# A change to a kernel

A Trainium2 kernel in raw Bass. Each change is traced through the code before it is run; then its result is given, and at the end why.

## The inputs

From the reference program:

~~~python
kernel_name = 'mk_decoder_postln_d4_seqx_r8_a9c818'
~~~

The reference program's inputs, by name, type and shape:

~~~text
x: float32 [16, 64, 128]
ctx_1024: float32 [16, 64, 128]
mask_BxSx1_ff1: float32 [16, 64, 1]
mask_BxS2_bk0: bool [16, 64]
mask_SxS2_bk1: bool [64, 64]
mask_Bx1xSxS2_ik1: int32 [16, 1, 64, 64]
L0_attn_Wq_w: float32 [128, 128]
L0_attn_Wq_b: float32 [128]
L0_attn_Wk_w: float32 [128, 128]
L0_attn_Wk_b: float32 [128]
L0_attn_Wv_w: float32 [128, 128]
L0_attn_Wv_b: float32 [128]
L0_attn_Wo_w: float32 [128, 128]
L0_attn_Wo_b: float32 [128]
L0_attn_Ww_w: float32 [16, 128]
L0_attn_Ww_b: float32 [16]
L0_attn_Wr_w: float32 [16, 128]
L0_attn_Wr_b: float32 [16]
L0_xattn_WQ: float32 [128, 128]
L0_xattn_bQ: float32 [128]
L0_xattn_WK: float32 [128, 128]
L0_xattn_bK: float32 [128]
L0_xattn_WV: float32 [128, 128]
L0_xattn_bV: float32 [128]
L0_xattn_WO: float32 [128, 128]
L0_xattn_bO: float32 [128]
L0_ffn_wqkv: float32 [2, 128, 1536]
L0_ffn_q_scale: float32 [2, 64]
L0_ffn_k_scale: float32 [2, 64]
L0_ffn_wo: float32 [2, 512, 128]
L0_ffn_ln_g: float32 [2, 128]
L0_ffn_ln_b: float32 [2, 128]
L0_ffn_w1: float32 [2, 128, 682]
L0_ffn_b1: float32 [2, 682]
L0_ffn_w2: float32 [2, 341, 128]
L0_ffn_b2: float32 [2, 128]
L1_attn_W_qkv: float32 [384, 128]
L1_xattn_Wq: float32 [128, 128]
L1_xattn_bq: float32 [128]
L1_xattn_Wk: float32 [128, 128]
L1_xattn_bk: float32 [128]
L1_xattn_Wv: float32 [128, 128]
L1_xattn_bv: float32 [128]
L1_xattn_Wo: float32 [128, 128]
L1_xattn_bo: float32 [128]
L1_ffn_scores: float32 [512, 8]
L1_ffn_expert_weights: float32 [512, 2]
L1_ffn_top_experts: int32 [512, 2]
L1_ffn_w1: float32 [128, 1024]
L1_ffn_w2: float32 [1024, 128]
L2_attn_W_in: float32 [128, 128]
L2_attn_b_in: float32 [128]
L2_attn_W_out: float32 [128, 128]
L2_attn_b_out: float32 [128]
L2_attn_decay: float32 []
L2_attn_mix: float32 []
L2_xattn_Wqkv: float32 [128, 384]
L2_xattn_bqkv: float32 [384]
L2_xattn_Wo: float32 [128, 128]
L2_xattn_bo: float32 [128]
L2_ffn_w_router: float32 [16, 128]
L2_ffn_gate_up_proj: float32 [16, 128, 512]
L2_ffn_down_proj: float32 [16, 256, 128]
L2_ffn_w_gate: float32 [256, 128]
L2_ffn_w_up: float32 [256, 128]
L2_ffn_w_down: float32 [128, 256]
L3_attn_W_q: float32 [128, 128]
L3_attn_W_k: float32 [128, 128]
L3_attn_W_v: float32 [128, 128]
L3_attn_W_o: float32 [128, 128]
L3_attn_b_o: float32 [128]
L3_attn_rel_emb: float32 [511, 8]
L3_xattn_Wq: float32 [128, 128]
L3_xattn_Wk: float32 [128, 128]
L3_xattn_Wv: float32 [128, 128]
L3_xattn_Wo: float32 [128, 128]
L3_ffn_Wg: float32 [8, 128]
L3_ffn_W1: float32 [8, 128, 512]
L3_ffn_b1: float32 [8, 512]
L3_ffn_W2: float32 [8, 512, 128]
L3_ffn_b2: float32 [8, 128]
~~~

## The kernel

This version passes the check below. Parts that the changes do not touch are left out, as marked.

~~~python
from contextlib import ExitStack
import numpy as np
import concourse.bass as bass
from concourse import mybir
ALU = mybir.AluOpType
ACT = mybir.ActivationFunctionType
F32 = mybir.dt.float32
I32 = mybir.dt.int32
U8 = mybir.dt.uint8
BF16 = mybir.dt.bfloat16
AX = mybir.AxisListType
P = 128
B, S = 16, 64
# ... lines 14 to 16 left out
NT = HALF // P
MT = 2 * NT
# ... lines 19 to 25 left out
ATT = ["x0", "a1", "x1", "x2", "a3", "x3"]
# ... lines 27 to 49 left out
class Tally:
    def __init__(self):
        self.count = {}
    def __call__(self, sem, n=1):
        self.count[id(sem)] = self.count.get(id(sem), 0) + n
# ... lines 55 to 63 stand in the diff
GAP = 0.4
CONTEXT_EARLY = 1.3
TAIL_PACE = 0.6
CHUNK_PACE = 0.35
SHIFT = {("dve", "kv"): 0.1, ("act", "project"): 0.1, ("dve", "scores"): 0.15, ("dve", "values"): 0.3,
         ("dve", "residual"): 0.15, ("dve", "finish"): -0.4,
         ("act", "kv"): 0.05, ("act", "scores"): 0.6, ("act", "turn"): 0.15, ("act", "fold"): 0.1,
         ("act", "finish"): 0.05, ("pool", "project"): -0.3, ("pool", "scores"): 0.35, ("pool", "residual"): 0.25}
def chain_order(stages, engine):
    plan, ready, busy = [], [0.0] * MT, 0.0
    for k, name in enumerate(stages):
# ... lines 75 to 82 left out
        subs = 2 if name == "x2" else 1
        pace = subs if name in ATT else TAIL_PACE
        start = busy - pace if name in ATT else -pace
        for t in range(MT):
            start = max(ready[t], start + pace)
            for s_ in range(subs):
                for step, after in steps.items():
# ... lines 90 to 95 stand in the diff
        if name in ATT:
            busy = start + pace + steps["values"] - ATT_STEPS["values"]
    for _, _, u, name, step in sorted(plan):
        subs = 2 if name == "x2" else 1
# ... lines 100 to 102 left out
        for lag, step in enumerate(steps):
# ... lines 104 to 145 left out
        for step, ns in queue.items():
# ... lines 147 to 162 left out
        n, start, step = min(picks, key=lambda p: p[1])
# ... lines 164 to 177 left out
def decoder(nc, small, early, xperm, xtok, ctxT, mrow, mcol, mtok, pad_rows, att_rows, ik_rows, exw,
# ... lines 179 to 182 left out
    RAWS, VS_WIDE, VS_NARROW = 3, 6, 4
# ... lines 184 to 186 left out
    with ExitStack() as ctx:
        def sb(name, shape, dt=F32):
            return ctx.enter_context(nc.sbuf_tensor(name, shape, dt))
        def sem(name):
            return ctx.enter_context(nc.semaphore(name))
# ... lines 192 to 194 left out
        X = sb("X", [P, MT, P])
        X1 = sb("X1", [P, MT, P])
        XB = sb("XB", [P, MT, P])
        XT = sb("XT", [P, TOK])
# ... lines 199 to 213 stand in the diff
        relp = sb("relp", [P, 8, S])
        bqm = sb("bqm", [P, 6, 2])
# ... lines 216 to 221 left out
        m_tok = sb("m_tok", [P, MT])
# ... lines 223 to 226 left out
        ew = sb("ew", [P, NT])
# ... lines 228 to 236 left out
        QM = sb("QM", [P, 4, 2, 2, S])
# ... lines 238 to 240 left out
        zero = sb("zero", [P, P])
# ... lines 242 to 249 left out
        def w(name, a=0, b=None):
            o, n = at[name]
            return W[:, o + a:o + (n if b is None else b)]
# ... lines 253 to 269 left out
        before = PM[:, :, :, :].rearrange("p a b q -> p (a b q)")[:, 0:(BLOCKS + 1) * NE2].rearrange("p (j e) -> p j e", e=NE2)
# ... lines 271 to 302 left out
        bank = [ctx.enter_context(nc.psum_tensor(f"bank{i}", [P, 512], F32)) for i in range(8)]
        first_in, rest_in, masks_in, f0_in, f1_in, g_in, e2_in, e3_in = (sem(n) for n in (
            "first_in", "rest_in", "masks_in", "f0_in", "f1_in", "g_in", "e2_in", "e3_in"))
        rel_stored = [sem(f"rel_stored{i}") for i in range(2)]
        rel_back = [sem(f"rel_back{i}") for i in range(4)]
        out_sent = sem("out_sent")
        dve_link, act_link, pool_link = sem("dve_link"), sem("act_link"), sem("pool_link")
        pool_init, init_dve, mixed_ready, mixed_full, quad_ready, masked = (sem(n) for n in (
            "pool_init", "init_dve", "mixed_ready", "mixed_full", "quad_ready", "masked"))
        proj_full, qT_full, state_full, mix_full = (sem(n) for n in ("proj_full", "qT_full", "state_full", "mix_full"))
        qT_ready, ot_stored, sq_ready, rn0_ready = (sem(n) for n in (
# ... lines 314 to 329 stand in the diff
         ua_full, down_full, again_full) = (sem(n) for n in (
             "fq_full", "fk_full", "tq_full", "tk_full", "f_scored", "f_turned", "v2_full", "valued2", "out_full", "restored", "normed", "ug_full", "ua_full", "down_full", "again_full"))
        (q_squared, q_raw, k_squared, k_raw, rn_ready, qm_ready, kt_ready, f_exped, pm_ready, v2_ready, ot_ready,
         h2_ready, act_ready, yf_ready) = (sem(n) for n in (
             "q_squared", "q_raw", "k_squared", "k_raw", "rn_ready", "qm_ready", "kt_ready", "f_exped", "pm_ready",
             "v2_ready", "ot_ready", "h2_ready", "act_ready", "yf_ready"))
        (q_summed, ss_ready, q_rotated, k_rotated, zr_ready, f_capped, f_mx, sum_ready, x1_ready, hn_ready,
         h_ready, again_used) = (sem(n) for n in (
             "q_summed", "ss_ready", "q_rotated", "k_rotated", "zr_ready", "f_capped", "f_mx",
             "sum_ready", "x1_ready", "hn_ready", "h_ready", "again_used"))
        zk_ready, f_centered, pn_ready = (sem(n) for n in ("zk_ready", "f_centered", "pn_ready"))
        logit_full, choice_full, rank_full, gate_mid, up_mid, xe_full, h_turned, block_full = (sem(n) for n in (
            "logit_full", "choice_full", "rank_full", "gate_mid", "up_mid", "xe_full", "h_turned", "block_full"))
        score_ready, choice_ready, silu_ready, xe_ready, hT_ready, xs_ready = (sem(n) for n in (
            "score_ready", "choice_ready", "silu_ready", "xe_ready", "hT_ready", "xs_ready"))
        lg_ready, one_ready, slot_ready, mid_ready, block_ready = (sem(n) for n in (
            "lg_ready", "one_ready", "slot_ready", "mid_ready", "block_ready"))
        scattered, y_stored, gathered = sem("scattered"), sem("y_stored"), sem("gathered")
        xg_in = [sem(f"xg_in{i}") for i in range(2)]
        b2_full, h3_full, o3_full = (sem(n) for n in ("b2_full", "h3_full", "o3_full"))
        h3_ready = sem("h3_ready")
        gap_ready, acc_ready, o3_used = (sem(n) for n in ("gap_ready", "acc_ready", "o3_used"))
# ... lines 352 to 360 left out
        WIDE = [a for a in ATT if a != "x2"]
# ... lines 362 to 371 left out
            return pairs[:, 0:4, (u % 4) * P:(u % 4 + 1) * P]
        def q_slot(name, t):
# ... lines 374 to 383 stand in the diff
        block = ctx.enter_context(nc.Block())
        @block.sync
        def _(sp):
            sp.dma_start(W[:, 0:n_first], small[:, 0:n_first]).then_inc(first_in, 16)
            sp.dma_start(XP, xperm).then_inc(first_in, 16)
            sp.dma_start(W[:, n_first:], small[:, n_first:]).then_inc(rest_in, 16)
            sp.dma_start(cap[:, 0], mrow).then_inc(masks_in, 16)
            sp.dma_start(m_col[:, :], mcol).then_inc(masks_in, 16)
            sp.dma_start(m_pad[:, :, :], pad_rows).then_inc(masks_in, 16)
            sp.dma_start(m_att[:, :], att_rows).then_inc(masks_in, 16)
            sp.dma_start(m_ik[:, :, :], ik_rows).then_inc(masks_in, 16)
            sp.dma_start(m_tok[:, :], mtok).then_inc(masks_in, 16)
            sp.dma_start(X[:, :, :], xtok).then_inc(masks_in, 16)
            sp.dma_start(CT[:, :], ctxT).then_inc(masks_in, 16)
            sp.dma_start(ew2[:, :, :], exw[:, 0:NT, :]).then_inc(masks_in, 16)
            a1, a2 = eat["f1.wqkv"][0], eat["g.w1"][0]
            sp.wait_ge(ot_stored, 8)
# ... lines 401 to 407 stand in the diff
                sp.dma_start(e2_w[:, e:e + 4, 0:2 * NF2], gup[e:e + 4].rearrange("e p n -> p e n")).then_inc(e2_in, 16)
                for c in range(2):
                    sp.dma_start(e2_w[:, e:e + 4, 2 * NF2 + c * P:2 * NF2 + (c + 1) * P],
                                 down[e:e + 4, c * P:(c + 1) * P, :].rearrange("e p n -> p e n")).then_inc(e2_in, 16)
            sp.wait_ge(scattered, 16 * MT)
            for i, (a, b) in enumerate(BATCHES):
                rows = pr[:, :, :, :, :].rearrange("p z i b k -> p (z i) (b k)")
                home = rows[:, a:b, :] if b <= 16 else sm[:, 0:2, :].rearrange("p z (i n) -> p (z i) n", n=P)[:, a - 16:b - 16, :]
                sp.dma_start(home, slots_x[a * P:b * P, :].rearrange("(i p) n -> p i n", p=P)).then_inc(xg_in[min(i, 1)], 16)
            for j in range(BLOCKS):
                sp.wait_ge(block_ready, j + 1)
                sp.dma_start(slots_y[j * P:(j + 1) * P, :], YB[j]).then_inc(y_stored, 16)
            sp.wait_ge(block_full, BLOCKS)
            for e in range(0, NE3, 4):
                sp.dma_start(w1_w[:, e:e + 4, :], e3w1[e:e + 4].rearrange("e p n -> p e n")).then_inc(e3_in, 16)
# ... lines 423 to 425 left out
            for t in range(MT):
                for b in (2 * t, 2 * t + 1):
                    sp.wait_ge(rel_ready, b + 1)
                    sp.dma_start(scratch.ap()[b].rearrange("(p n) -> p n", n=512),
                                 G[:, b % 4, :]).then_inc(rel_stored[b % 2], 16)
                for b in (2 * t, 2 * t + 1):
                    sp.wait_ge(rel_stored[b % 2], 16 * (t + 1))
                    if b >= 4:
                        sp.wait_ge(rel_added, 2 * (t - 1))
                    for c in range(2):
                        skew = bass.AP(tensor=scratch, offset=b * P * 512 + c * S * 512 + S - 1,
                                       ap=[[511, S], [1, 512]])
                        sp.dma_start(RB[b % 4][c * S:(c + 1) * S, :], skew).then_inc(rel_back[b % 4], 16)
# ... lines 439 to 443 left out
        def _(pe):
            due = Tally()
            hold = {}
            def fill(b, used_by):
                if b in hold:
                    pe.wait_ge(*hold[b])
                hold[b] = (used_by, due(used_by))
                return bank[b]
            mm = pe.matmul
            ident = w("ident")
# ... lines 454 to 482 left out
            def chain(*stages):
                at_ = {}
                for name, step, u, t, s_ in chain_order(stages, "pe"):
                    a = att.get(name)
                    if a:
                        wide = a["heads"] == 16
                        V, blk = values_of(name, t)
                        src = CT if a["ctx"] else XT
# ... lines 491 to 528 left out
                    if step == "project" and s_ == 0:
                        pe.wait_ge(xt_ready, at_["x", t])
                        mm(fill(4, q_split)[:, 0:P], w(f"{name}.q") if wide else mixed[:, 1, :], tile(XT, t), start=True,
                           stop=True).then_inc(q_full, 1)
                        at_["q", t] = due.now(q_split)
                    if step == "rel":
                        pe.wait_ge(q_split, at_["q", t])
                        for b in range(2):
                            mm(fill(6 + b, rel_ready)[:, :], Q[:, q2 + b, :, :].rearrange("p c q -> p (c q)"),
                               relp[:, :, :].rearrange("p h k -> p (h k)"), start=True, stop=True).then_inc(rel_full, 1)
                    if step == "scores":
                        pe.wait_ge(q_split, at_["q", t])
                        pe.wait_ge(k_split, at_["k", u])
                        freed = {None: centered, "rel": rel_added}.get(a["mask"], capped)
                        ps = [fill(r, freed) for r in range(2)]
                        for b in range(2):
                            for r in range(2):
# ... lines 546 to 549 left out
                                if b == 1:
                                    last.then_inc(scored, 1)
                    if step == "turn":
                        pe.wait_ge(exped, due(exped, 2))
                        for h in range(2):
                            ps = fill(2 + h, pt_ready)
                            for p in range(4):
                                last = pe.transpose(tile(ps, p), pr[:, u % 2, 4 * h + p, :, :].rearrange(
                                    "p b k -> p (b k)"), ident)
                            last.then_inc(turned, 1)
                        at_["p", u] = due.now(pt_ready)
                    if step == "values":
# ... lines 562 to 583 stand in the diff
                        x_to_features(X, t, 5, said, x_turned)
                        at_["x", t] = due.now(said)
            def gelu_chunk(c, x_at):
                if c == 0:
                    pe.wait_ge(g_in, 16)
                    pe.wait_ge(xt_ready, x_at)
                if c < 8:
                    mm(fill(2 + c % 2, chunk_ready)[:, :], early_w("g.w1", c * P, (c + 1) * P), half(XT, 0),
# ... lines 592 to 599 left out
            def first_ffn():
                for step, l, t, n in local["pe"]:
                    h = HT[:, 2 * t:2 * t + 2, :].rearrange("p b k -> p (b k)")
                    b_ = LOCAL_BANK[step]
                    if step in ("q", "k"):
                        i = 0 if step == "q" else 1
                        pe.wait_ge(f0_in if l == 0 else f1_in, 16)
                        pe.wait_ge(ht_ready, n + 1)
# ... lines 608 to 695 left out
            def top1_ffn():
# ... lines 697 to 710 left out
                def turn(j):
# ... lines 712 to 738 left out
            def top2_ffn():
# ... lines 740 to 763 left out
                for hh in range(2):
                    pe.wait_ge(choice_ready, hh + 1)
                    ps = fill(hh, acc_ready)
                    for t in range(NT):
                        last = mm(tile(ps, t), tile(gT, NT * hh + t), w("e3.b2")[0:NE3, :], start=True, stop=True)
                    last.then_inc(b2_full, 1)
                for i in range(1, len(TOP2) + 1):
# ... lines 771 to 777 stand in the diff
            chain("f1", "a1", "x1", "g", "gelu", "ema", "x2")
            top1_ffn()
            chain("top1", "a3", "x3")
            top2_ffn()
        @block.scalar
        def _(act):
            due = Tally()
            def inverse_roots(dst, src):
                act.activation(src, src, ACT.Ln).then_inc(act_link, 1)
# ... lines 787 to 790 left out
            for step, g in lagged(MIX0, 8):
# ... lines 792 to 798 left out
                if step == "state":
                    act.wait_ge(qT_full, g + 1)
                    act.copy(QTp[:, j, :], bank[2][:, 0:P]).then_inc(qT_ready, 1)
# ... lines 802 to 805 left out
            def shifted_out(t, b):
                act.wait_ge(x_turned, due(x_turned))
                src = bank[b][:, 0:P].rearrange("p (b k) -> p b k", b=2)
                act.copy(HT[0:S, 2 * t:2 * t + 2, :], src[0:S])
                act.copy(HT[S:P, 2 * t:2 * t + 2, 1:S], src[S:P, :, 0:S - 1]).then_inc(ht_ready, 1)
            def chain(*stages):
                for name, step, u, t, s_ in chain_order(stages, "act"):
# ... lines 813 to 819 left out
                    if step == "inner":
                        act.wait_ge(inner_full, due(inner_full))
                        act.activation(tile(G[:, 0, :], t % 4), bank[4][:, 0:P], ACT.Relu, bias=w("ema.bin")).then_inc(inner_ready, 1)
                    if step == "kv":
                        act.wait_ge(k_full, due(k_full))
# ... lines 825 to 829 left out
                        last.then_inc(k_split, 1)
                    if step == "project" and s_ == 0:
                        act.wait_ge(q_full, due(q_full))
# ... lines 833 to 836 left out
                        last.then_inc(q_split, 1)
                    if step == "rel":
                        for b in (2 * t, 2 * t + 1):
                            act.wait_ge(rel_full, b + 1)
                            if b >= 4:
                                act.wait_ge(rel_stored[b % 2], 16 * ((b - 4) // 2 + 1))
                            act.copy(G[:, b % 4, :], bank[6 + b % 2][:, :]).then_inc(rel_ready, 1)
                    if step == "scores":
                        ready = centered if a["mask"] is None else pcentered
                        for b in range(2):
                            act.wait_ge(ready, due(ready))
                            act.activation(pr[:, u % 2, 4 * b:4 * b + 4, :, :].rearrange("p g b k -> p b g k"),
                                           sm[:, 2 * (u % 2) + b, :].rearrange("p (b g k) -> p b g k", b=2, g=4),
                                           ACT.Exp, scale=a["scale"]).then_inc(exped, 1)
                    if step == "turn":
                        for h in range(2):
# ... lines 853 to 858 stand in the diff
                    if step == "finish":
                        if name == "x0":
                            shifted_out(t, 5)
                        else:
# ... lines 863 to 869 stand in the diff
                        act.preload_act_table_set("natural_log_exp_and_others")
                    if step in ("rn", "ex", "ug"):
                        exps = step != "ug"
                    if step == "q":
# ... lines 874 to 879 left out
                        act.copy(RAW[:, n % RAWS, 0, :], bank[LOCAL_BANK["q"][0]][:, :]).then_inc(q_raw, 1)
                    if step == "k":
# ... lines 882 to 887 left out
                        act.copy(RAW[:, n % RAWS, 1, :], bank[LOCAL_BANK["k"][0]][:, :]).then_inc(k_raw, 1)
# ... lines 889 to 891 left out
                    if step == "v":
# ... lines 893 to 895 left out
                        act.copy(VS[:, t % 4, :], bank[LOCAL_BANK["v"][0]][:, :]).then_inc(v2_ready, 1)
                    if step == "tq":
                        if n >= 2:
                            act.wait_ge(f_scored, n - 1)
# ... lines 900 to 996 left out
            act.wait_ge(zeroed, 1)
# ... lines 998 to 1004 left out
        def _(dve):
            due = Tally()
            def link(ins):
                ins.then_inc(dve_link, 1)
                dve.wait_ge(dve_link, due(dve_link))
            tt, ts, stt = dve.tensor_tensor, dve.tensor_scalar, dve.scalar_tensor_tensor
            def turned_weights():
# ... lines 1012 to 1019 left out
            def rel_rows():
                tt(relp[:, :, :], bc(w("rel"), [P, 8, S], 1), bc(w("pair16"), [P, 8, S], 2), ALU.mult)
            def rotary(l):
                for i, (table, scale) in enumerate((("cosq", "qs"), ("sinq", "qsr"), ("cosk", "ks"), ("sink", "ksr"))):
                    tt(rot[:, l, i, :], w(table), w(f"f{l}.{scale}"), ALU.mult)
            def token_shift():
# ... lines 1026 to 1031 stand in the diff
                link(ts(fade[:, :, :], fade[:, :, :], w("decay"), None, ALU.mult))
                ts(omix[:, :], w("mix"), -1.0, 1.0, ALU.mult, ALU.add).then_inc(init_dve, 1)
            def mask_x0():
                dve.wait_ge(masks_in, 16 * 9)
                c0 = cap[:, 0]
                link(tt(c0, c0, bc(m_col[:, :], [P, MB, S], 2), ALU.mult))
# ... lines 1038 to 1040 left out
            def mask_x2():
# ... lines 1042 to 1044 left out
                ts(c1, c1, -1e9 / att["x2"]["scale"], None, ALU.add).then_inc(masked, 1)
# ... lines 1046 to 1048 left out
            def rank_tables():
                link(dve.memset(ones[:, :], 1.0))
                dve.tensor_tensor_scan(tri[:, :], ones[:, :], w("ident"), 0.0, ALU.mult, ALU.add)
                dve.tensor_tensor_scan(steps24[:, :], ones[:, 0:BLOCKS + 1], ones[:, 0:BLOCKS + 1], 0.0, ALU.mult, ALU.add)
# ... lines 1053 to 1059 stand in the diff
                j = g % 2
                if step == "project":
                    if g >= 2:
                        dve.wait_ge(rn0_ready, g - 1)
# ... lines 1064 to 1067 left out
                    link(dve.tensor_reduce(SS[:, j, :], SQ[:, j, :].rearrange("p (h d) -> p h d", d=8), AX.X,
                                           ALU.add))
                    ts(SS[:, j, :], SS[:, j, :], 1e-24, None, ALU.max).then_inc(ss0_ready, 1)
                if step == "scale":
# ... lines 1072 to 1081 left out
                    tt(VW[:, j, :].rearrange("p (h d) -> p h d", d=8),
                       Z[:, j, 256:384].rearrange("p (h d) -> p h d", d=8),
                       bc(SG[:, j, 0:16], [P, 16, 8], 2), ALU.mult).then_inc(vw_ready, 1)
                if step == "state":
                    if g >= 2:
                        dve.wait_ge(mix_full, g - 1)
                    for h in range(2):
                        dve.wait_ge(state_full, 2 * g + h + 1)
                        tt(AM[:, j, 4 * h:4 * h + 4, :], bank[4 + h][:, :].rearrange("p (s n) -> p s n", s=4),
                           bc(w("blocks"), [P, 4, P], 1), ALU.mult).then_inc(am_ready, 1)
# ... lines 1092 to 1104 left out
            dve.wait_ge(init_dve, 1)
# ... lines 1106 to 1109 left out
            def finish(src, t):
                dve.wait_ge(rstd_ready, due(rstd_ready))
                ts(X[:, t, :], src, mv[:, t % 4, 0:1], rstd[:, t % 4, :], ALU.subtract, ALU.mult).then_inc(x_ready, 1)
                norm_at[t % 4] = due(x_ready)
            def own_norm_done(t):
                if t % 4 in norm_at:
# ... lines 1116 to 1122 stand in the diff
                    if a:
                        wide = a["heads"] == 16
                        n = 16 if wide else 8
                        d = n // 2
                        V, blk = values_of(name, t)
                    if step == "mix":
                        dve.wait_ge(xt_ready, xt_at[t])
# ... lines 1130 to 1132 left out
                        stt(y[:, :, 1:S], x[:, :, 0:S - 1], omix[:, :], y[:, :, 1:S], ALU.mult, ALU.add).then_inc(inp_ready, 1)
                    if step == "inner":
                        dve.wait_ge(inner_ready, due(inner_ready))
                        dve.tensor_tensor_scan(tile(G[:, 1, :], t % 4), fade[:, :, :].rearrange("p b k -> p (b k)"),
                                               tile(G[:, 0, :], t % 4), 0.0, ALU.mult, ALU.add).then_inc(ema_ready, 1)
                    if step in ("project", "back") and name in BIASED and s_ == 0:
# ... lines 1139 to 1149 stand in the diff
                        if u == 0 and a["mask"] in CAPS:
                            dve.wait_ge(masked, a["mask"] + 1)
                        for b in range(2):
                            slot = 2 * (u % 2) + b
                            dve.wait_ge(scored, due(scored))
                            sc = bank[b][:, :].rearrange("p (h k) -> p h k", h=8)
                            dst = sm[:, slot, :].rearrange("p (h k) -> p h k", h=8)
                            top = mx[:, slot, :]
                            if a["mask"] is None:
                                link(dve.tensor_reduce(top, sc, AX.X, ALU.max))
                                tt(dst, sc, bc(top, [P, 8, S], 2), ALU.subtract).then_inc(centered, 1)
                                continue
                            if a["mask"] == "rel":
# ... lines 1163 to 1168 left out
                                link(tt(dst, dst, bc(w("causal"), [P, 8, S], 1), ALU.min))
                            else:
                                four = lambda v: v.rearrange("p (b g) k -> p b g k", b=2)
                                tt(four(dst), four(sc), bc(CAPS[a["mask"]][:, 2 * t:2 * t + 2, :], [P, 2, 4, S], 2),
                                   ALU.min).then_inc(capped, 1)
                                dve.wait_ge(capped, due(capped))
# ... lines 1175 to 1193 stand in the diff
                            stats(X[:, t, :], t)
                            continue
                        out_ = res[:, t % 4, :]
# ... lines 1197 to 1210 stand in the diff
                        stats(out_, t)
                    if step == "finish":
                        finish(X[:, t, :] if name == "gelu" and t >= NT else res[:, t % 4, :], t)
                        if name != "x0":
                            xt_at[t] = due(xt_ready)
# ... lines 1216 to 1409 left out
        def _(pool):
            due = Tally()
            def link(ins):
                ins.then_inc(pool_link, 1)
                pool.wait_ge(pool_link, due(pool_link))
# ... lines 1415 to 1431 stand in the diff
                if step == "scale":
                    pool.wait_ge(vw_ready, g + 1)
                    if g >= 2:
                        pool.wait_ge(state_full, 2 * g - 2)
                    tt(VJ[:, j, :, :], bc(VW[:, j, :], [P, 8, P], 1), bc(w("seq_of"), [P, 8, P], 2),
                       ALU.mult).then_inc(vj_ready, 1)
            pool.wait_ge(rest_in, 16)
            pool.wait_ge(masks_in, 16 * 9)
            def rstds(t):
# ... lines 1441 to 1450 stand in the diff
                    if step in ("project", "back") and name in BIASED and s_ == 0:
                        if t in at_:
                            pool.wait_ge(x_ready, at_[t])
                        if name == "top1":
                            pool.wait_ge(gathered, 16 * MT)
                        if name == "x0":
                            link(ts(XB[:, t, :], w("x0.bo"), m_tok[:, t:t + 1], None, ALU.mult))
                            tt(XB[:, t, :], X[:, t, :], XB[:, t, :], ALU.add).then_inc(xb_ready, 1)
                        else:
                            b = w("Abo") if name == "a0" else w("ema.bout") if name == "ema" else X1[:, t, :] if name == "top1" else w(
                                f"{name}.bo")
                            tt(XB[:, t, :], X[:, t, :], b, ALU.add).then_inc(xb_ready if name in ATT else xtail_ready, 1)
                    if step == "scores" and att[name]["mask"] is not None:
                        for b in range(2):
# ... lines 1465 to 1467 left out
                            tt(v, v, bc(mx[:, slot, :], [P, 8, S], 2), ALU.subtract).then_inc(pcentered, 1)
                    if step == "residual":
                        rstds(t)
# ... lines 1471 to 1478 stand in the diff
                        pool.wait_ge(k_rotated, n + 1)
                        zk = RAW[:, n % RAWS, 1, :].rearrange("p (h d) -> p h d", d=S)
                        tt(zk, zk, bc(rn[:, t, 8:16], [P, 8, S], 2), ALU.mult).then_inc(zk_ready, 1)
                    if step == "ce":
                        pool.wait_ge(f_mx, n + 1)
                        v = sm[:, t % 2, :].rearrange("p (h k) -> p h k", h=8)
                        tt(v, v, bc(mx[:, t % 2, :], [P, 8, S], 2), ALU.subtract).then_inc(f_centered, 1)
                    if step == "pn":
                        pool.wait_ge(sum_ready, n + 1)
                        v = PR(t).rearrange("p (g k) -> p g k", g=8)
# ... lines 1489 to 1499 stand in the diff
            pool.wait_ge(e2_in, 16 * 13)
            for t in range(MT):
# ... lines 1502 to 1508 stand in the diff
                                        bass.IndirectOffsetOnAxis(ap=slot[:, t:t + 1], axis=0)).then_inc(gathered, 16)
            chain("top1", "a3", "x3")
# ... lines 1511 to 1552 left out
def kernel(**inputs):
# ... lines 1554 to 1563 left out
    weights = {
# ... lines 1565 to 1572 left out
    for a, (q, k, v, o, bq, bk, bv, bo) in weights.items():
# ... lines 1574 to 1576 left out
    fill = np.zeros(3 * P - HID, np.float32)
# ... lines 1578 to 1588 left out
    parts.update({
# ... lines 1590 to 1595 left out
        "rel": np.tile(i["L3_attn_rel_emb"][0:S].T, (16, 1)),
# ... lines 1597 to 1601 left out
    ew = i["L1_ffn_expert_weights"]
# ... lines 1603 to 1625 left out
~~~

## The check

Each version is built for the chip and then run in the instruction-level simulator with its race detector on. The run must end, and the outputs must be finite and agree with the reference within bounds. A version can fail by a data race, a semaphore race, a deadlock, NaN or inf, wrong values, a read of memory that it has not written, or a refusal by the build. The simulator fills memory that was never written with NaN and refuses most reads of bytes that still belong to an earlier tile.

## Change 1, to the kernel above

~~~diff
--- before.py
+++ after.py
@@ -55,9 +55,9 @@
         return self.count[id(sem)]
     def now(self, sem):
         return self.count.get(id(sem), 0)
-ATT_STEPS = {"kv": 0, "project": 0.3, "scores": 1.1, "turn": 2.5, "values": 3.7, "fold": 4.9, "residual": 5.4,
+ATT_STEPS = {"kv": 0, "weights": 1.05, "project": 0.3, "scores": 1.1, "turn": 2.5, "values": 3.7, "fold": 4.9, "residual": 5.4,
              "finish": 6.65}
-REL_STEPS = {"kv": 2.0, "project": 0.3, "rel": 1.15, "scores": 4.1, "turn": 5.5, "values": 6.7, "fold": 7.9,
+REL_STEPS = {"kv": 2.0, "weights": 3.0, "project": 0.3, "rel": 1.15, "scores": 4.1, "turn": 5.5, "values": 6.7, "fold": 7.9,
              "residual": 8.4, "finish": 9.65}
 TAIL_STEPS = {"back": 0.35, "residual": 0.35, "finish": 1.6}
 EMA_STEPS = {"mix": 0, "inner": 0.8, "back": 1.9, "residual": 1.9, "finish": 3.15}
@@ -90,6 +90,8 @@
                     if step == "kv" and name[0] == "x":
                         after -= CONTEXT_EARLY
                     if step in ("fold", "residual", "finish") and s_ != subs - 1:
+                        continue
+                    if step == "weights" and t + s_:
                         continue
                     plan.append((start + s_ + after + SHIFT.get((engine, step), 0), k, subs * t + s_, name, step))
             ready[t] = start + subs - 1 + steps["finish"] + GAP
@@ -199,15 +201,18 @@
         HT = sb("HT", [P, MB, S])
         CT = sb("CT", [P, TOK])
         Q = sb("Q", [P, 2 * VS_WIDE, 2, S])
-        VX = sb("VX", [P, VS_WIDE, 8, 34])
-        VX32 = sb("VX32", [P, VS_NARROW, 16, 18])
+        VX = sb("VX", [P, VS_WIDE, 16, 9])
+        VX32 = sb("VX32", [P, VS_NARROW, 32, 5])
         sm = sb("sm", [P, 4, 512])
         mx = sb("mx", [P, 4, 8])
         pr = sb("pr", [P, 2, 8, 2, S])
         pT = sb("pT", [P, 2, 8, P])
-        rs = sb("rs", [P, 2, 8, 2])
+        rs = sb("rs", [P, 2, 2, 8])
         ON = sb("ON", [P, 4, 2, P])
-        ON32 = sb("ON32", [P, 2, 2, P])
+        OB = sb("OB", [P, 4, P])
+        pick16 = sb("pick16", [P, 2, 2, S])
+        pick32 = sb("pick32", [P, 2, 2, S])
+        WO = sb("WO", [P, 2, 2, 2, P])
         oT = sb("oT", [P, 2, P])
         cap = sb("cap", [P, 2, MB, S])
         bkm = sb("bkm", [P, 6, 16])
@@ -314,16 +319,16 @@
             "qT_ready", "ot_stored", "sq_ready", "rn0_ready"))
         z_ready, ss0_ready, vw_ready, am_ready, vj_ready = (sem(n) for n in (
             "z_ready", "ss0_ready", "vw_ready", "am_ready", "vj_ready"))
-        q_full, v_full, k_full, scored, turned, valued, folded, y_full, x_turned, inner_full, rel_full = (sem(n) for n in (
-            "q_full", "v_full", "k_full", "scored", "turned", "valued", "folded", "y_full", "x_turned", "inner_full", "rel_full"))
-        q_split, k_split, exped, pt_ready, o_ready, xt_ready, ht_ready, inner_ready, rel_ready = (sem(n) for n in (
-            "q_split", "k_split", "exped", "pt_ready", "o_ready", "xt_ready", "ht_ready", "inner_ready", "rel_ready"))
+        wo_full, q_full, v_full, k_full, scored, turned, valued, folded, y_full, x_turned, inner_full, rel_full = (sem(n) for n in (
+            "wo_full", "q_full", "v_full", "k_full", "scored", "turned", "valued", "folded", "y_full", "x_turned", "inner_full", "rel_full"))
+        wo_ready, q_split, k_split, exped, pt_ready, o_ready, xt_ready, ht_ready, inner_ready, rel_ready = (sem(n) for n in (
+            "wo_ready", "q_split", "k_split", "exped", "pt_ready", "o_ready", "xt_ready", "ht_ready", "inner_ready", "rel_ready"))
         (v_split, capped, mx_ready, centered, on_ready, var_ready, x_ready, y_used, inp_ready, ema_ready,
          rel_added) = (sem(n) for n in (
              "v_split", "capped", "mx_ready", "centered", "on_ready", "var_ready", "x_ready", "y_used", "inp_ready",
              "ema_ready", "rel_added"))
-        xb_ready, xtail_ready, on_clear, pcentered, rstd_ready, zeroed, ew_ready = (sem(n) for n in (
-            "xb_ready", "xtail_ready", "on_clear", "pcentered", "rstd_ready", "zeroed", "ew_ready"))
+        xb_ready, xtail_ready, pcentered, rstd_ready, zeroed, ew_ready = (sem(n) for n in (
+            "xb_ready", "xtail_ready", "pcentered", "rstd_ready", "zeroed", "ew_ready"))
         chunk_full, chunk_ready, gelu_done, gelu_out = (sem(n) for n in (
             "chunk_full", "chunk_ready", "gelu_done", "gelu_out"))
         (fq_full, fk_full, tq_full, tk_full, f_scored, f_turned, v2_full, valued2, out_full, restored, normed, ug_full,
@@ -374,10 +379,8 @@
             return (ATT.index(name) * MT + t) % VS_WIDE
         def values_of(name, t):
             if name == "x2":
-                return VX32[:, t % VS_NARROW], 18
-            return VX[:, (WIDE.index(name) * MT + t) % VS_WIDE], 34
-        def spread(name, t):
-            return ON32[:, t % 2] if name == "x2" else ON[:, t % 4]
+                return VX32[:, t % VS_NARROW], 5
+            return VX[:, (WIDE.index(name) * MT + t) % VS_WIDE], 9
         def bc(ap, shape, dim):
             return ap.unsqueeze(dim).to_broadcast(shape)
         local = local_plan()
@@ -401,7 +404,7 @@
             sp.dma_start(big[:, 0:a1], early[:, 0:a1]).then_inc(f0_in, 16)
             sp.dma_start(big[:, a1:a2], early[:, a1:a2]).then_inc(f1_in, 16)
             sp.dma_start(big[:, a2:ewidth], early[:, a2:ewidth]).then_inc(g_in, 16)
-            sp.wait_ge(pool_init, 9)
+            sp.wait_ge(pool_init, 5)
             sp.dma_start(slots_x.rearrange("(i p) n -> p i n", p=P), bc(zero[:, :], [P, BLOCKS, P], 1)).then_inc(e2_in, 16)
             sp.wait_ge(gelu_done, 1)
             for e in range(0, NE2, 4):
@@ -562,22 +565,36 @@
                         pe.wait_ge(pt_ready, at_["p", u])
                         pe.wait_ge(v_split, at_["v", t])
                         ps = fill(6, on_ready)
+                        ps = [ps, fill(7, on_ready)]
                         for p in range(8):
-                            last = mm(ps[:, p * blk:(p + 1) * blk], pT[:, u % 2, p, :],
-                                      V[:, 8 * s_ + p, :],
-                                      start=True, stop=True)
-                        last.then_inc(valued, 1)
+                            for c in range(2):
+                                for b in range(2):
+                                    r, m = slice(b * S, (b + 1) * S), slice(c * S, (c + 1) * S)
+                                    last = mm(ps[b][m, p * blk:(p + 1) * blk], pT[r, u % 2, p, m], V[r, 16 * s_ + 2 * p + c, :],
+                                              start=True, stop=True)
+                                    if p == 7 and c == 1:
+                                        last.then_inc(valued, 1)
                         at_["on", t] = due.now(on_ready)
+                    if step == "weights":
+                        ps = fill(7, wo_ready)
+                        for c in range(2):
+                            pick = (pick16 if wide else pick32)[:, c, :, :].rearrange("p b n -> p (b n)")
+                            last = mm(ps[:, c * P:(c + 1) * P], pick, w(f"{name}.o"), start=True, stop=True)
+                        last.then_inc(wo_full, 1)
+                        at_["wo", name] = due.now(wo_ready)
                     if step == "fold":
                         pe.wait_ge(on_ready, at_["on", t])
-                        ps = fill(7, o_ready)
-                        for b in range(2):
-                            last = mm(ps[:, b * S:(b + 1) * S], spread(name, t)[:, b, :], w("fold"), start=True, stop=True)
-                        last.then_inc(folded, 1)
+                        pe.transpose(fill(7, o_ready)[:, 0:P], OB[:, t % 4, :], ident).then_inc(folded, 1)
                         at_["o", t] = due.now(o_ready)
                     if step == "residual" and a:
                         pe.wait_ge(o_ready, at_["o", t])
-                        mm(fill(7, y_used)[:, 0:P], oT[:, t % 2, :], w(f"{name}.o"), start=True, stop=True).then_inc(y_full, 1)
+                        pe.wait_ge(wo_ready, at_["wo", name])
+                        ps = fill(6, y_used)
+                        for b in range(2):
+                            for c in range(2):
+                                last = mm(ps[b * S:(b + 1) * S, 0:P], oT[:, t % 2, c * S:(c + 1) * S],
+                                          WO[:, a["i"] % 2, b, c, :], start=(c == 0), stop=(c == 1))
+                        last.then_inc(y_full, 1)
                     if step == "finish":
                         pe.wait_ge(x_ready, due(x_ready))
                         said = ht_ready if name == "x0" else xt_ready
@@ -771,7 +788,7 @@
                     if i < len(TOP2):
                         up(i)
                     down_(i - 1)
-            pe.wait_ge(pool_init, 9)
+            pe.wait_ge(pool_init, 5)
             chain("a0", "x0")
             pe.wait_ge(init_dve, 1)
             first_ffn()
@@ -853,6 +870,12 @@
                             act.wait_ge(turned, due(turned))
                             act.copy(pT[:, u % 2, 4 * h:4 * h + 4, :],
                                      bank[2 + h][:, :].rearrange("p (h n) -> p h n", h=4)).then_inc(pt_ready, 1)
+                    if step == "weights":
+                        act.wait_ge(wo_full, due(wo_full))
+                        for b in range(2):
+                            r = slice(b * S, (b + 1) * S)
+                            last = act.copy(WO[r, a["i"] % 2, b, :, :].rearrange("p c n -> p (c n)"), bank[7][r, 0:2 * P])
+                        last.then_inc(wo_ready, 1)
                     if step == "fold":
                         act.wait_ge(folded, due(folded))
                         act.copy(oT[:, t % 2, :], bank[7][:, 0:P]).then_inc(o_ready, 1)
@@ -863,7 +886,7 @@
                             act.wait_ge(x_turned, due(x_turned))
                             act.copy(tile(XT, t), bank[5][:, 0:P]).then_inc(xt_ready, 1)
             def first_ffn():
-                act.wait_ge(zeroed, 2)
+                act.wait_ge(zeroed, 1)
                 exps = False
                 for step, l, t, n in local["act"]:
                     if step in ("rn", "ex") and not exps:
@@ -1026,6 +1049,13 @@
                 dve.tensor_copy(next_token[:, 1:P], w("ident", 0, P - 1))
                 link(dve.memset(next_token[:, 0:1], 0.0))
                 link(dve.memset(next_token[:, S:S + 1], 0.0))
+            def head_picks():
+                for c in range(2):
+                    for v, d in ((pick16, 8), (pick32, 4)):
+                        for b in range(2):
+                            last = dve.tensor_copy(v[:, c, b, :].rearrange("p (h d) -> p h d", d=d),
+                                                   w("ident").rearrange("p (h c d) -> p c h d", c=2, d=d)[:, c, :, :])
+                link(last)
             def fading():
                 link(dve.memset(fade[:, :, :], 1.0))
                 link(dve.memset(fade[:, :, 0:1], 0.0))
@@ -1053,7 +1083,7 @@
                 ts(full8[:, :], w("down8"), -float(P), float(P * MT), ALU.mult, ALU.add)
                 link(dve.memset(newrow[:, :, :], 1.0))
                 link(dve.memset(newrow[:, :, 0:1], 0.0))
-            between = {0: token_shift, 7: rank_tables, 1: turned_weights, 2: mask_x0, 3: rel_rows, 4: lambda: rotary(0), 5: lambda: rotary(1),
+            between = {7: head_picks, 0: token_shift, 7: rank_tables, 1: turned_weights, 2: mask_x0, 3: rel_rows, 4: lambda: rotary(0), 5: lambda: rotary(1),
                        6: fading}
             dve.wait_ge(first_in, 32)
             for step, g in lagged(MIX0, 8):
@@ -1116,7 +1146,6 @@
                     dve.wait_ge(x_ready, norm_at[t % 4])
             def chain(*stages):
                 used = {}
-                cleared = False
                 xb_at, xt_at = {}, {}
                 for name, step, u, t, s_ in chain_order(stages, "dve"):
                     a = att.get(name)
@@ -1139,11 +1168,8 @@
                         xb_at[name, t] = due(xb_ready if a else xtail_ready)
                     if step == "kv" and s_ == 0:
                         dve.wait_ge(v_full, due(v_full))
-                        for b in range(2):
-                            r = slice(b * S, (b + 1) * S)
-                            last = tt(V[r, :, b * n:(b + 1) * n], bank[4][r, 0:P].rearrange("p (h d) -> p h d", d=n),
-                                      w(f"{name}.bv")[r].rearrange("p (h d) -> p h d", d=n), ALU.add)
-                        last.then_inc(v_split, 1)
+                        tt(V[:, :, 0:d], bank[4][:, 0:P].rearrange("p (h d) -> p h d", d=d),
+                           w(f"{name}.bv").rearrange("p (h d) -> p h d", d=d), ALU.add).then_inc(v_split, 1)
                     if step == "scores":
                         if u % 2 in used:
                             dve.wait_ge(exped, used[u % 2])
@@ -1175,19 +1201,15 @@
                             dve.tensor_reduce(top, dst, AX.X, ALU.max).then_inc(mx_ready, 1)
                         used[u % 2] = due(exped, 2)
                     if step == "values":
-                        dve.wait_ge(valued, due(valued))
-                        o = bank[6][:, 0:8 * blk].rearrange("p (h n) -> p h n", h=8)
-                        link(dve.reciprocal(rs[:, u % 2, :, :], o[:, :, 2 * n:2 * n + 2]))
-                        if not cleared:
-                            dve.wait_ge(on_clear, due(on_clear))
-                            cleared = True
-                        for c in range(2):
-                            r = slice(c * S, (c + 1) * S)
-                            src = o[r, :, 0:2 * n].rearrange("p h (b c d) -> p b c h d", b=2, c=2)
-                            dst = spread(name, t)[r].rearrange("p b (h c d) -> p b c h d", c=2, d=d)
-                            last = tt(dst[:, :, c, 8 * s_:8 * s_ + 8, :], src[:, :, c, :, :],
-                                      bc(rs[r, u % 2, :, :].rearrange("p h b -> p b h"), [S, 2, 8, d], 3), ALU.mult)
-                        last.then_inc(on_ready, 1)
+                        o = [bank[6 + b][:, 0:8 * blk].rearrange("p (h n) -> p h n", h=8) for b in range(2)]
+                        for b in range(2):
+                            dve.wait_ge(valued, due(valued))
+                            last = dve.reciprocal(rs[:, u % 2, b, :], o[b][:, :, d])
+                        link(last)
+                        dst = OB[:, t % 4, :].rearrange("p (b s h d) -> p b s h d", b=2, s=2 if name == "x2" else 1, d=d)
+                        for b in range(2):
+                            tt(dst[:, b, s_, :, :], o[b][:, :, 0:d], bc(rs[:, u % 2, b, :], [P, 8, d], 2),
+                               ALU.mult).then_inc(on_ready, 1)
                     if step == "residual":
                         own_norm_done(t)
                         if name == "gelu" and t >= NT:
@@ -1197,14 +1219,15 @@
                         if name in BIASED:
                             dve.wait_ge(xb_ready if a else xtail_ready, xb_at[name, t])
                         dve.wait_ge(y_full, due(y_full))
+                        y = bank[6 if a else 7][:, 0:P]
                         if name == "x0":
-                            stt(out_, bank[7][:, 0:P], m_tok[:, t:t + 1], XB[:, t, :], ALU.mult, ALU.add).then_inc(y_used, 1)
+                            stt(out_, y, m_tok[:, t:t + 1], XB[:, t, :], ALU.mult, ALU.add).then_inc(y_used, 1)
                         elif name == "gelu":
                             dve.wait_ge(ew_ready, 1)
-                            stt(out_, bank[7][:, 0:P], ew[:, t:t + 1], X[:, t, :], ALU.mult, ALU.add).then_inc(y_used, 1)
+                            stt(out_, y, ew[:, t:t + 1], X[:, t, :], ALU.mult, ALU.add).then_inc(y_used, 1)
                         else:
                             other = XB if name in BIASED else X1 if name == "f1" else X
-                            tt(out_, bank[7][:, 0:P], other[:, t, :], ALU.add).then_inc(y_used, 1)
+                            tt(out_, y, other[:, t, :], ALU.add).then_inc(y_used, 1)
                         dve.wait_ge(y_used, due(y_used))
                         if name == "f1":
                             link(tt(out_, out_, X[:, t, :], ALU.add))
@@ -1415,17 +1438,11 @@
             tt, ts = pool.tensor_tensor, pool.tensor_scalar
             power = w("neghalf")
             n_init = 0
-            for v in (VX[:, :, :, :], VX32[:, :, :, :], ON32[:, :, :, :], HT[:, :, 0:1], zero[:, :]):
-                pool.memset(v, 0.0).then_inc(pool_init, 1)
-                n_init += 1
-            pool.wait_ge(pool_init, n_init)
-            for b in range(2):
-                r = slice(b * S, (b + 1) * S)
-                for v, c in ((VX, 32), (VX32, 16)):
-                    pool.memset(v[r, :, :, c + b:c + b + 1], 1.0).then_inc(pool_init, 1)
-                    n_init += 1
-            pool.wait_ge(pool_init, n_init)
-            pool.memset(QM[:, :, :, :, :], 0.0).then_inc(zeroed, 1)
+            for v, number in ((VX[:, :, :, 8:9], 1.0), (VX32[:, :, :, 4:5], 1.0), (HT[:, :, 0:1], 0.0), (zero[:, :], 0.0),
+                              (WO[:, :, :, :, :], 0.0)):
+                pool.memset(v, number).then_inc(pool_init, 1)
+            pool.memset(QM[:, :, :, :, :], 0.0)
+            pool.memset(ON[:, :, :, :], 0.0).then_inc(zeroed, 1)
             pool.wait_ge(first_in, 32)
             for step, g in lagged(MIX0, 8):
                 j = g % 2
@@ -1441,10 +1458,6 @@
                 pool.wait_ge(var_ready, due(var_ready))
                 link(ts(veps[:, t % 4, :], mv[:, t % 4, 1:2], EPS, None, ALU.add))
                 tt(rstd[:, t % 4, :], veps[:, t % 4, :], power, ALU.pow).then_inc(rstd_ready, 1)
-            def clear_on():
-                if due.now(x_ready):
-                    pool.wait_ge(x_ready, due.now(x_ready))
-                pool.memset(ON[:, :, :, :], 0.0).then_inc(on_clear, 1)
             def chain(*stages):
                 at_ = {}
                 for name, step, u, t, s_ in chain_order(stages, "pool"):
@@ -1471,8 +1484,6 @@
                     if step == "finish":
                         at_[t] = due(x_ready)
             def first_ffn():
-                pool.wait_ge(x_ready, due.now(x_ready))
-                pool.memset(ON[:, :, :, :], 0.0).then_inc(zeroed, 1)
                 for step, l, t, n in local["pool"]:
                     if step == "zk":
                         pool.wait_ge(rn_ready, n + 1)
@@ -1489,11 +1500,8 @@
                         tt(v, v, bc(mx[:, 2 + t % 2, :], [P, 8, S], 2), ALU.mult).then_inc(pn_ready, 1)
                     if step == "st":
                         rstds(t)
-            clear_on()
             chain("a0", "x0")
             first_ffn()
-            pool.wait_ge(f_scored, 2 * MT)
-            pool.memset(ON[:, :, :, :], 0.0).then_inc(on_clear, 1)
             tt(ew[:, :].unsqueeze(2), ew2[:, :, 0:1], ew2[:, :, 1:2], ALU.add).then_inc(ew_ready, 1)
             chain("f1", "a1", "x1", "g", "gelu", "ema", "x2")
             pool.wait_ge(slot_ready, 1)
@@ -1502,7 +1510,6 @@
                 pool.wait_ge(xs_ready, t + 1)
                 pool.indirect_dma_start(slots_x, bass.IndirectOffsetOnAxis(ap=slot[:, t:t + 1], axis=0), XB[:, t, :],
                                         None).then_inc(scattered, 16)
-            pool.memset(ON[:, :, :, :], 0.0).then_inc(on_clear, 1)
             pool.wait_ge(y_stored, 16 * BLOCKS)
             for t in range(MT):
                 pool.indirect_dma_start(X1[:, t, :], None, slots_y,
~~~

### Trace

1. Hunks in order.
   - `ATT_STEPS`/`REL_STEPS` gain a `"weights"` step, and `chain_order` skips it unless `t + s_` is 0.
   - Buffers: `VX` becomes [P,6,16,9], `VX32` [P,4,32,5] and `rs` [P,2,2,8]. `ON32` goes. `OB`, `pick16`, `pick32` and `WO` are new.
   - Semaphores: `wo_full` and `wo_ready` are added, `on_clear` removed. `values_of` returns widths 5 and 9; `spread` goes.
   - The SP and PE waits on `pool_init` fall from 9 to 5.
   - PE: values use banks 6 and 7, weights use bank 7, fold is a transpose into bank 7, attention residual uses bank 6.
   - ACT: copies bank 7 into `WO`; waits `zeroed` 1 instead of 2.
   - DVE: `head_picks` is defined, the `between` dict edited, and the kv, values and residual steps rewritten.
   - Pool: the initial memsets are rewritten and the `ON` clears removed.

2. Pool initialisation. The tuple has five entries (`VX` col 8, `VX32` col 4, `HT`, `zero`, `WO`), each with `.then_inc(pool_init, 1)`, total 5. The SP wait and the PE wait both ask for 5. Constant and count agree.

3. `zeroed`. The `QM` memset has no increment; the `ON` memset after it gives 1. Does `zeroed >= 1` cover `QM`? Each Q7 core works through its share of instructions in turn, and the Trainium skill's GPSIMD page says an instruction completes only when all eight cores are done. A core finishing its `ON` share has finished its `QM` share, so 1 covers both. ACT's two printed waits ask for 1, which is reachable.

4. Removed `ON` clears. They went with `pool.wait_ge(x_ready, ...)` and `pool.wait_ge(f_scored, 2 * MT)`, which protected `ON` from being overwritten while in use. Attention values now write `OB`, so the printed attention code no longer dirties `ON`. No printed line reads `ON` any more; the FFN's uses are left out. Nothing printed contradicts clearing it once.

5. Value bytes. DVE writes `V[:, :, 0:d]`: for d = 8, 16 heads by 8 columns, 128 elements matching `bank[4][:, 0:P]`. For x2, d = 4, 32 heads, again 128. Column d holds Pool's 1.0. All nine (or five) columns that PE reads have a writer, and PE's `pool_init` wait precedes its first chain.

6. PE values. For p = 0, c = 0: b = 0 reads rows 0:64 and writes `ps[0][0:64, 0:9]`; b = 1 reads rows 64:128 and writes `ps[1][0:64, 0:9]`. The last trip, p = 7, c = 1, uses V index 15, or 31 for x2 with `s_` = 1, inside the shapes. Could row tiles collide in one bank? Row tile b always writes bank 6+b, so the two row tiles never share one. `valued` rises by one per b, and DVE waits `due(valued)` once per b.

7. DVE values. `o[b][:, :, d]` is [P,8], as is `rs[:, u % 2, b, :]`. `link(last)` covers the earlier reciprocal too, since VectorE is strict FIFO and the pipeline empties. `on_ready` gets two increments; PE fills two banks with `on_ready`, one due each, and `at_["on", t]` is the later. `OB` for d = 8 splits as b 2, s 1, h 8, d 8 = 128; for x2 as 2·2·8·4 = 128. Shapes agree.

8. Fold and residual. The transpose of `OB` puts feature b·64 + ... on partitions, and `oT` columns are tokens. `WO[r, i%2, b]` is filled only on half b and zero elsewhere, so `mm(ps[b*S:...], oT[:, ..., c*S:...], WO[:, ..., b, c, :])` sums c = 0 and 1 with start on c = 0. The two b groups lie in different quadrants, so one start does not clear the other's bits. DVE reads `bank[6 if a else 7]`, matching the `fill(6, y_used)`.

9. PE weights. The stationary operand is `(pick16 if wide else pick32)[:, c, :, :]`, flattened to [P,128]. It is issued for every attention stage, x0 first. Who writes `pick16`? The only printed writer is `dve.tensor_copy(v[:, c, b, :]...)` inside `head_picks`. Is `head_picks` run?

10. The line is `between = {7: head_picks, 0: token_shift, 7: rank_tables, 1: turned_weights, ...`. Key 7 appears twice in one Python dict literal, and the last value wins. So `between[7]` is `rank_tables`, and `head_picks` is held by no entry. Entries are 0 token_shift, 1 turned_weights, 2 mask_x0, 3 rel_rows, 4 and 5 rotary, 6 fading, 7 rank_tables.

11. Could another line call it? The consumer of `between` is left out, but it lies outside the diff and cannot name `head_picks`, which the diff introduces. Pool's memsets do not include the picks, and no DMA names them. `pick16` and `pick32` have no writer at all.

12. Is the read reached? x0 runs in `chain("a0", "x0")`, the first PE chain. Its weights step at t = 0 waits only on bank 7's prior use through `fill(7, wo_ready)`, and nothing waits on a DVE pick signal, so no hang hides the read. PE loads 128 columns of never-written SBUF, which the simulator holds as NaN. Anything that went on would copy NaN into `WO` and on into every attention output.

13. `WO` slot reuse. Slot `a["i"] % 2` is rewritten two attention stages later by ACT, after `wo_full` from PE; that PE instruction sits behind the earlier stage's residual matmuls if the sorted plan orders it so. The full sort values are left out; at most this is a possible race, and later than step 12.

14. Ranking. The unwritten `pick16` read is certain on every schedule and occurs in the first attention stage. The expected failure is a read of memory that was never written; if it were only noticed through its value, it would appear as NaN in bank 7 or `WO`.

Verdict before the run: it reads memory that it has not written, or goes out of bounds (chance of passing: 3 in 100).

### Result

The version read memory that it had not written, or went out of bounds.

~~~text
RuntimeError: Attempt to read data for sbuf tensor pick16 (id: 25) accessed memory that's uninitialized
~~~

## Trying a fix

Steps 9 to 11 found it: `pick16` in the message is the stationary operand of the `weights` matmul, and `head_picks`, its only writer, loses key 7 of `between` to `rank_tables`. A repair must run both; sharing entry 7 needs no guess about which other keys are consumed.

~~~diff
--- before.py
+++ after.py
@@ -1084,5 +1084,5 @@
                 link(dve.memset(newrow[:, :, :], 1.0))
                 link(dve.memset(newrow[:, :, 0:1], 0.0))
-            between = {7: head_picks, 0: token_shift, 7: rank_tables, 1: turned_weights, 2: mask_x0, 3: rel_rows, 4: lambda: rotary(0), 5: lambda: rotary(1),
+            between = {0: token_shift, 7: lambda: (head_picks(), rank_tables()), 1: turned_weights, 2: mask_x0, 3: rel_rows, 4: lambda: rotary(0), 5: lambda: rotary(1),
                        6: fading}
             dve.wait_ge(first_in, 32)
~~~

Entry 7 now writes both pick tensors and links before `rank_tables`. By the printed step times, several a0 residuals precede x0's `weights`, so `fill(7, wo_ready)` waits on a `y_used` that DVE raises after the picks, likely ordering the read. The `due` tally absorbs the extra link. The main risk is a fault that the NaN read hid, in `WO` reuse or the bank 6 and 7 order; the head arithmetic recounts correctly, so passing is likely. Chance of passing: 85 in 100.

The patched version passed the check.

The pass confirms that both functions run from entry 7; the patched version was not run on a chip. The patch cures the fault, adds no wait on PE and gives up nothing of the change. The forecast's `y_used` order rests on left-out planner lines, and the pass does not show which wait carried it: x0's "project" on PE also waits for `xt_ready`, which follows DVE's `x_ready`.

## Why change 1 failed

The rule is the check's own: the operands of a plain matmul, such as `pick16` here, must be written before they are read. The repeated key is Python's rule, under which the last value wins. Before the change no such operand existed: the attention residual took `w(f"{name}.o")` straight from the loaded weights. On a chip the code itself would do harm, since `WO` would be built from whatever those bytes held instead of the selection matrix.

The trace in hindsight. The trace's forecast was right, with the right cause. Steps 9 to 11 decided it: sole writer, duplicate key, no other caller.

Step 8 is false in "`oT` columns are tokens". `ps[b][m, ...]` with `m = slice(c * S, (c + 1) * S)` and V index `16 * s_ + 2 * p + c` makes the 128 columns 2 head parities by 64 query positions; the batch half b sits on the partitions. Its sum over c still holds.

Step 13 rested on left-out planner lines and the unseen `a["i"]`; the patched version keeps that `WO` reuse, and its pass shows only that the check found no race there. Step 4 rested on left-out FFN lines.

To carry over. When a change adds a set-up function to a dict literal of scheduled calls, check that its key is not already used there, and trace each new buffer to a writer that is really called before its first read.
